# A change to a kernel

A Trainium2 kernel in raw Bass. Each change is traced through the code before it is run; then its result is given, and at the end why.

## The inputs

The reference program's inputs, by name, type and shape:

~~~text
x: float32 [8, 256, 128]
ctx_1024: float32 [8, 256, 128]
g_xattn: float32 [4]
g_ffn: float32 [4]
L0_xattn_Wq: float32 [128, 128]
L0_xattn_bq: float32 [128]
L0_xattn_Wk: float32 [128, 128]
L0_xattn_bk: float32 [128]
L0_xattn_Wv: float32 [128, 128]
L0_xattn_bv: float32 [128]
L0_xattn_Wo: float32 [128, 128]
L0_xattn_bo: float32 [128]
L0_ffn_Wr: float32 [128, 8]
L0_ffn_br: float32 [8]
L0_ffn_W_up: float32 [4, 128, 341]
L0_ffn_b_up: float32 [4, 341]
L0_ffn_W_down: float32 [8, 341, 128]
L0_ffn_b_down: float32 [8, 128]
L1_xattn_ln_gamma: float32 [128]
L1_xattn_ln_beta: float32 [128]
L1_xattn_w_q: float32 [128, 1024]
L1_xattn_w_kv: float32 [128, 2048]
L1_xattn_w_out: float32 [1024, 128]
L1_xattn_b_out: float32 [128]
L1_xattn_gate: float32 [1]
L1_ffn_W_fc: float32 [512, 128]
L1_ffn_ln_w: float32 [512]
L1_ffn_ln_b: float32 [512]
L1_ffn_W_proj: float32 [128, 512]
L2_xattn_Wq: float32 [128, 128]
L2_xattn_Wk: float32 [128, 128]
L2_xattn_Wv: float32 [128, 128]
L2_xattn_Wp: float32 [128, 128]
L2_xattn_bp: float32 [128]
L2_ffn_W1: float32 [8, 128, 512]
L2_ffn_b1: float32 [8, 512]
L2_ffn_W2: float32 [8, 512, 128]
L2_ffn_b2: float32 [8, 128]
L2_ffn_Wr: float32 [128, 8]
L2_ffn_br: float32 [8]
L3_xattn_W_proj: float32 [128, 128]
L3_xattn_b_proj: float32 [128]
L3_ffn_router_w: float32 [128, 8]
L3_ffn_up_w: float32 [8, 128, 512]
L3_ffn_down_w: float32 [8, 512, 128]
~~~

## The kernel

This version passes the check below. Parts that the changes do not touch are left out, as marked.

~~~python
import numpy as np
import concourse.bass as bass
from concourse import mybir
from contextlib import ExitStack
F32 = mybir.dt.float32
F32R = mybir.dt.float32r
BF16 = mybir.dt.bfloat16
I32 = mybir.dt.int32
ALU = mybir.AluOpType
ACT = mybir.ActivationFunctionType
AX = mybir.AxisListType
P = 128
B, S, D = 8, 256, 128
TPB = S // P
NT = B * TPB
H = 16
DH = D // H
HU = H // 2
# ... lines 19 to 21 left out
F = 512
# ... lines 23 to 30 left out
class Chip:
    def __init__(self, nc, ctx, arrays):
# ... lines 33 to 37 left out
        self.ident = sb("ident", [P, P])
# ... lines 39 to 49 left out
        self.banks = [ctx.enter_context(nc.psum_tensor(f"bank{i}", [P, 512], F32)) for i in range(8)]
    def sb(self, name, shape, dt=F32):
        return self.ctx.enter_context(self.nc.sbuf_tensor(name, shape, dt))
    def sem(self, name):
        return self.ctx.enter_context(self.nc.semaphore(name))
# ... lines 55 to 65 left out
def need(eng, sem, value):
    if value > 0:
        eng.wait_ge(sem, value)
# ... lines 69 to 72 left out
def start_block(c, weights, mask):
# ... lines 74 to 79 left out
    stats, rstd_ready, xn_ready, xT_ready, xnT_ready = (
        c.sem(s) for s in ("ln0_stats", "ln0_rstd", "ln0_xn", "ln0_xT", "ln0_xnT"))
    with ExitStack() as own:
# ... lines 83 to 87 left out
        xn = sb("ln0_xn_t", [P, 2, 4, D])
        with nc.Block() as block:
            @block.sync
            def _(sp):
# ... lines 92 to 95 left out
                for sem, dst, src in weights:
                    sp.dma_start(dst, src).then_inc(sem, 16)
# ... lines 98 to 101 left out
            def _(g):
# ... lines 103 to 110 left out
                g.tensor_copy(c.identb[:], c.ident[:]).then_inc(const, 1)
# ... lines 112 to 120 left out
            def _(act):
                act.wait_ge(gate_in, 32)
                act.activation(c.gates_t[:], c.gates_t[:], ACT.Tanh).then_inc(gate_t, 1)
                for q in range(4):
                    act.wait_ge(xT_ready, q + 1)
                    act.copy(c.xnT[:, 4 * q:4 * q + 4, :], c.banks[q][:, :]).then_inc(xnT_ready, 1)
            @block.vector
            def _(v):
# ... lines 129 to 135 left out
                def normalise(q):
                    v.wait_ge(stats, 2 * CH * (q + 1))
                    v.wait_ge(rstd_ready, 2 * (q + 1))
                    if q >= 2:
                        v.wait_ge(xT_ready, q - 1)
                    for t in range(CH * q, CH * (q + 1)):
                        v.tensor_scalar(xn[:, q % 2, t % CH, :], c.x[:, t, :], mv[:, t, 0:1], rstd[:, t:t + 1],
                                        ALU.subtract, ALU.mult).then_inc(xn_ready, 1)
# ... lines 144 to 149 left out
            def _(pe):
                pe.wait_ge(const, 4)
                for q in range(4):
                    pe.wait_ge(xn_ready, 4 * q + 4)
                    for t in range(4):
                        m = pe.transpose(c.banks[q][:, t * P:(t + 1) * P], xn[:, q % 2, t, :], c.ident[:])
                    m.then_inc(xT_ready, 1)
def banded_attention(c, L, w, gate):
    nc = c.nc
    W = P + WINDOW
# ... lines 160 to 166 stand in the diff
    pre = f"L{L}_"
    sem = lambda n: c.sublayer_sem(pre + n)
    (ct_in0, ct_in1, proj_q, proj_v, split_q, va_ready, stacked0, stacked1, n_ready, max_ready, shT_ready, sh_ready,
     shifted, t_ready, p_ready, pv_ready, o_ready, trT_ready, rc_ready, cn_ready, cnT_ready, cnT_copied,
     po_ready, resid, st_ready, mv_ready, rstd_ready, xn_ready, xT_ready, xnT_ready, zeroed, far_cut, banded,
# ... lines 172 to 180 left out
    with ExitStack() as own:
        sb = lambda n, s, d=F32: own.enter_context(nc.sbuf_tensor(pre + n, s, d))
        ct = sb("ct", [P, 2, S])
        parts = sb("parts", [P, 4, S], F32R)
# ... lines 185 to 188 left out
        mx = sb("mx", [P, 2, HU, TPB])
        sh = sb("sh", [HU, 2, 2, S], F32R)
        pt = sb("pt", [P, PR, TPB, W])
        os_ = sb("os", [P, 2, S])
        rc = sb("rc", [P, 2, TPB, 4])
        cn = sb("cn", [P, TPB, D])
        cnT = sb("cnT", [P, S])
        st = sb("st", [P, TPB, 6])
        ve = sb("ve", [P, TPB])
        xn = sb("xn", [P, TPB, D])
        batch = lambda b: slice(TPB * b, TPB * (b + 1))
        with nc.Block() as block:
            @block.sync
            def _(sp):
                def load_ctx(b):
                    if b >= 2:
                        sp.wait_ge(proj_v, b - 1)
                    sp.dma_start(ct[:, b % 2, :], c.a["ctxT"][:, b * S:(b + 1) * S]).then_inc(ct_in[b % 2], 16)
                def stack(u):
                    b, hf, r = u // 2, u % 2, u % RING
                    sp.wait_ge(split_q, 4 * (b + 1))
# ... lines 210 to 221 left out
                def shift(u):
                    sp.wait_ge(sh_ready, 2 * (u + 1))
                    sp.wait_ge(n_ready, (u + 1) * HU)
                    for k in range(2):
                        sp.dma_start(QS[SHIFT_ROW + k:SHIFT_ROW + k + 1, u % RING, :, :].bitcast(F32),
                                     sh[:, u % 2, k, :].bitcast(F32)).then_inc(shifted, 16)
# ... lines 228 to 239 left out
            def _(pe):
                def project_qk(b):
                    xs = c.xnT[:, TPB * b:TPB * (b + 1), :].rearrange("p t n -> p (t n)")
                    need(pe, split_q, 4 * b)
                    need(pe, sh_ready, 4 * (b - 1))
# ... lines 245 to 257 stand in the diff
                              start=True, stop=False, skip_group_check=True)
                def scores(u, h):
# ... lines 260 to 278 left out
                def pv(u, g):
# ... lines 280 to 282 left out
                    pe.wait_ge(va_ready, u // 2 + 1)
                    for t in range(TPB):
                        for j in range(4):
                            n = 4 * G + j
                            h = n % H
                            m = pe.matmul(OPB[32 * j:32 * j + 32, lo[t]:lo[t] + W], va[:, u // 2 % 3, t, h, :],
                                          pt[:, n % PR, t, :], start=(t == 0), stop=(t == 1),
                                          skip_group_check=True)
# ... lines 291 to 322 stand in the diff
                project_qk(0)
# ... lines 324 to 330 stand in the diff
                            scores(t, h)
                        if T:
                            scores_t(t - 2, h)
                        if h == 1:
# ... lines 335 to 366 stand in the diff
            def _(act):
                def split_q_high(b):
                    act.wait_ge(proj_q, b + 1)
# ... lines 370 to 378 stand in the diff
                    need(act, pv_ready, (n - PR) // 4 + 1)
                    src = TPS[n % 2][:, 0:TPB * W].rearrange("p (t n) -> p t n", t=TPB)
                    act.activation(pt[:, n % PR, :, :], src, ACT.Exp, scale=scale).then_inc(p_ready, 1)
                def copy_ctx(u, g):
                    G = 2 * u + g
                    act.wait_ge(pv_ready, G + 1)
                    need(act, trT_ready, G - 1)
                    act.copy(os_[:, G % 2, :], OPB[:, 0:S]).then_inc(o_ready, 1)
# ... lines 387 to 418 stand in the diff
                            split_k_high(t // 2 + 1)
            @block.gpsimd
            def _(g):
# ... lines 422 to 428 left out
                g.tensor_scalar(w["bo"], w["bo"], gate, None, ALU.mult).then_inc(gated_bias, 1)
                g.wait_ge(gated_bias, 1)
                for b in range(B):
                    xs = c.x[:, TPB * b:TPB * (b + 1), :]
# ... lines 433 to 449 left out
                for t in range(U + 6):
                    b5 = (t - 5) // 2
                    for h in range(HU):
                        n = (t - 2) * HU + h
                        if 0 <= n < U * HU:
# ... lines 455 to 461 stand in the diff
                v3 = lambda ap: ap.rearrange("p (t h d) -> p t h d", t=TPB, h=H)
# ... lines 463 to 471 stand in the diff
                    if b == 0:
                        v.wait_ge(zeroed, 1)
                    need(v, pv_ready, 4 * (b - 2))
# ... lines 475 to 483 stand in the diff
                    n = u * HU + h
# ... lines 485 to 487 left out
                    v.tensor_reduce(mx[:, u % 2, h, :], NPS[n % 2][:, 0:TPB * W].rearrange("p (t n) -> p t n", t=TPB),
                                    AX.X, ALU.max).then_inc(max_ready, 1)
# ... lines 490 to 503 stand in the diff
                    if G % 4 == 0:
                        need(v, cnT_ready, G // 4)
                    h0 = 4 * G % H
                    for t in range(TPB):
                        i = v.tensor_tensor(cn[:, t, h0 * DH:(h0 + 4) * DH].rearrange("p (j d) -> p j d", j=4),
                                            o4[:, t, :, 0:DH],
                                            rc[:, G % 2, t, :].rearrange("p (j a) -> p j a", a=1).broadcast_to([P, 4, DH]),
                                            ALU.mult)
                    i.then_inc(cn_ready, 1)
                def finish(b):
# ... lines 514 to 520 stand in the diff
                    v.wait_ge(st_ready, 2 * (b + 1))
                    for t in range(TPB):
                        v.bn_aggr(c.mv_all[:, TPB * b + t, :], st[:, t, :]).then_inc(mv_ready, 1)
                def normalise(b):
                    v.wait_ge(mv_ready, 2 * (b + 1))
                    v.wait_ge(rstd_ready, 2 * (b + 1))
                    need(v, xT_ready, b)
                    for t in range(TPB):
                        v.tensor_scalar(xn[:, t, :], c.x[:, TPB * b + t, :], c.mv_all[:, TPB * b + t, 0:1],
                                        c.rstd_all[:, TPB * b + t:TPB * b + t + 1],
                                        ALU.subtract, ALU.mult).then_inc(xn_ready, 1)
# ... lines 532 to 535 left out
                place_v(0)
                for r in range(1, RING):
# ... lines 538 to 562 stand in the diff
    NPS, TPS, PA, PB, OPB, MISC = c.banks[0:2], c.banks[2:4], c.banks[4], c.banks[5], c.banks[6], c.banks[7]
    U = 2 * B
    SHIFT_ROW = 3 * DH
    stack_loads = lambda u: 16 * (7 * (u // 2 + 1) - min(u // 2 + 1, RING // 2))
    pre = f"L{L}_"
    sem = lambda n: c.sublayer_sem(pre + n)
    (ct_in0, ct_in1, proj_q, proj_v, split_q, va_ready, stacked0, stacked1, n_ready, max_ready, shT_ready, sh_ready,
     shifted, t_ready, p_ready, pv_ready, o_ready, trT_ready, rc_ready, cn_ready, cnT_ready, cnT_copied,
     po_ready, resid, st_ready, mv_ready, rstd_ready, xn_ready, xT_ready, xnT_ready, zeroed, kf_ready, k_turned,
# ... lines 572 to 580 left out
    with ExitStack() as own:
        sb = lambda n, s, d=F32: own.enter_context(nc.sbuf_tensor(pre + n, s, d))
        ct = sb("ct", [P, 2, S])
        parts = sb("parts", [P, 4, S], F32R)
# ... lines 585 to 590 left out
        mx = sb("mx", [P, 2, HU, TPB])
        sh = sb("sh", [HU, 2, 2, S], F32R)
        pt = sb("pt", [P, PROBS, TPB, S])
        os_ = sb("os", [P, 2, S])
        rc = sb("rc", [P, 2, TPB, 4])
        cn = sb("cn", [P, TPB, D])
        cnT = sb("cnT", [P, S])
        st = sb("st", [P, TPB, 6])
        ve = sb("ve", [P, TPB])
        xn = sb("xn", [P, TPB, D])
        batch = lambda b: slice(TPB * b, TPB * (b + 1))
        with nc.Block() as block:
            @block.sync
            def _(sp):
                def load_ctx(b):
                    if b >= 2:
                        sp.wait_ge(proj_v, b - 1)
                    sp.dma_start(ct[:, b % 2, :], c.a["ctxT"][:, b * S:(b + 1) * S]).then_inc(ct_in[b % 2], 16)
                def stack(u):
                    b, hf, r = u // 2, u % 2, u % RING
                    sp.wait_ge(split_q, 4 * (b + 1))
# ... lines 612 to 623 left out
                def shift(u):
                    sp.wait_ge(sh_ready, 2 * (u + 1))
                    sp.wait_ge(n_ready, (u + 1) * HU)
                    for k in range(2):
                        sp.dma_start(QS[SHIFT_ROW + k:SHIFT_ROW + k + 1, u % RING, :, :].bitcast(F32),
                                     sh[:, u % 2, k, :].bitcast(F32)).then_inc(shifted, 16)
# ... lines 630 to 644 left out
            def _(pe):
                def project_qk(b):
                    xs = c.xnT[:, TPB * b:TPB * (b + 1), :].rearrange("p t n -> p (t n)")
                    need(pe, split_q, 4 * b)
                    need(pe, sh_ready, 4 * (b - 1))
                    if b >= 1:
                        pe.wait_ge(va_ready, b)
# ... lines 652 to 656 left out
                def project_v(b):
                    pe.wait_ge(k_turned, 2 * b + 2)
                    for t in range(TPB):
                        tok = ct[:, b % 2, t * P:(t + 1) * P]
                        pe.matmul(PB[:, t * D:(t + 1) * D], tok, w["WvT"], start=True, stop=True)
                        m = pe.matmul(PB[:, (2 + t) * D:(3 + t) * D], tok, w["WvTs"], start=True, stop=True)
                    m.then_inc(proj_v, 1)
# ... lines 664 to 681 left out
                def pv(u, g):
                    G = 2 * u + g
                    pe.wait_ge(p_ready, 4 * (G + 1))
                    need(pe, o_ready, G)
                    pe.wait_ge(va_ready, u // 2 + 1)
                    for t in range(TPB):
                        for j in range(4):
                            n = 4 * G + j
                            h = n % H
                            m = pe.matmul(OPB[32 * j:32 * j + 32, 0:S], va[:, u // 2 % 3, t, h, :],
                                          pt[:, n % PROBS, t, :], start=(t == 0), stop=(t == 1))
                    m.then_inc(pv_ready, 1)
                def turn_max(u):
                    pe.wait_ge(max_ready, (u + 1) * HU)
                    pe.wait_ge(va_ready, min(B, (u + 1) // 2 + 1 + (u + 1) % 2))
                    for t in range(TPB):
                        m = pe.transpose(PB[0:HU, t * P:(t + 1) * P], mx[:, u % 2, :, t], c.ident[:])
                    m.then_inc(shT_ready, 1)
                def turn_ctx(u, g):
                    G = 2 * u + g
                    pe.wait_ge(o_ready, G + 1)
                    need(pe, cn_ready, G)
                    for t in range(TPB):
                        m = pe.transpose(MISC[:, t * P:(t + 1) * P], os_[:, G % 2, t * P:(t + 1) * P], c.ident[:])
                    m.then_inc(trT_ready, 1)
                def turn_normed(b):
                    pe.wait_ge(cn_ready, 4 * (b + 1))
                    for t in range(TPB):
                        m = pe.transpose(MISC[:, t * P:(t + 1) * P], cn[:, t, :], c.ident[:])
                    m.then_inc(cnT_ready, 1)
                def out(b):
                    pe.wait_ge(cnT_copied, b + 1)
                    for t in range(TPB):
                        m = pe.matmul(MISC[:, t * D:(t + 1) * D], cnT[:, t * P:(t + 1) * P], w["WoT"],
                                      start=True, stop=True)
                    m.then_inc(po_ready, 1)
                def turn_ln(b):
                    pe.wait_ge(xn_ready, 2 * (b + 1))
                    for t in range(TPB):
                        m = pe.transpose(MISC[:, t * P:(t + 1) * P], xn[:, t, :], c.ident[:])
                    m.then_inc(xT_ready, 1)
                for s, all_loads in w["loaded"]:
                    pe.wait_ge(s, all_loads)
                project_qk(0)
                project_v(0)
                for t in range(U + 6):
                    N, T, T3 = t < U, 0 <= t - 2 < U, 0 <= t - 3 < U
                    b4, b5 = (t - 4) // 2, (t - 5) // 2
                    for h in range(HU):
                        if N:
                            scores(t, h)
                        if T:
                            scores_t(t - 2, h)
                        if h == 1:
                            if 0 <= t - 1 < U:
                                turn_max(t - 1)
                            if T3:
                                pv(t - 3, 1)
                        if h == 2 and t % 2 == 1 and 0 <= b5 < B:
                            pe.wait_ge(cn_ready, min(2 * t - 5, 2 * U))
                            turn_ln(b5)
                        if h == 3 and T3:
                            if t % 2 == 1 and b5 >= 0:
                                pe.wait_ge(xnT_ready, b5 + 1)
                            turn_ctx(t - 3, 1)
                        if h == 4 and t % 2 == 0 and 0 <= b4 < B:
                            turn_normed(b4)
                        if h == 5 and T:
                            pv(t - 2, 0)
                        if h == 5 and t % 2 == 0 and t // 2 + 1 < B:
                            project_qk(t // 2 + 1)
                        if h == 6 and t % 2 == 0 and 0 <= b4 < B:
                            out(b4)
                        if h == 7 and t % 2 == 0 and t // 2 + 1 < B:
                            project_v(t // 2 + 1)
                        if h == 7 and T:
                            if t % 2 == 0 and b4 >= 0:
                                pe.wait_ge(resid, b4 + 1)
                            if t % 2 == 1:
                                need(pe, cn_ready, 2 * (t - 3) + 2)
                            turn_ctx(t - 2, 0)
            @block.scalar
            def _(act):
                def split_q_high(b):
                    act.wait_ge(proj_q, b + 1)
# ... lines 767 to 769 left out
                    act.activation(parts[:, 0, :], PA[:, 0:S], ACT.Identity, bias=w["bq"]).then_inc(split_q, 1)
                def split_k_high(b):
                    act.wait_ge(kf_ready, b + 1)
                    act.copy(parts[:, 2, :], kf[:, 2, :]).then_inc(split_q, 1)
                def exps(u, h):
                    n = u * HU + h
                    act.wait_ge(t_ready, n + 1)
                    need(act, pv_ready, (n - PROBS) // 4 + 1)
                    src = TPS[n % 2][:, :].rearrange("p (t n) -> p t n", t=TPB)
                    act.activation(pt[:, n % PROBS, :, :], src, ACT.Exp, scale=scale).then_inc(p_ready, 1)
                def copy_ctx(u, g):
                    G = 2 * u + g
                    act.wait_ge(pv_ready, G + 1)
                    need(act, trT_ready, G - 1)
                    act.copy(os_[:, G % 2, :], OPB[:, 0:S]).then_inc(o_ready, 1)
                def copy_normed(b):
                    act.wait_ge(cnT_ready, b + 1)
                    need(act, po_ready, b)
                    act.copy(cnT[:], MISC[:, 0:S]).then_inc(cnT_copied, 1)
                def copy_ln(b):
                    act.wait_ge(xT_ready, b + 1)
                    act.copy(c.xnT[:, TPB * b:TPB * (b + 1), :].rearrange("p t n -> p (t n)"),
                             MISC[:, 0:S]).then_inc(xnT_ready, 1)
                for s, all_loads in w["loaded"]:
                    act.wait_ge(s, all_loads)
                split_q_high(0)
                split_k_high(0)
                for t in range(U + 6):
                    T, T3 = 0 <= t - 2 < U, 0 <= t - 3 < U
                    b4, b5 = (t - 4) // 2, (t - 5) // 2
# ... lines 800 to 815 left out
            def _(g):
# ... lines 817 to 823 left out
                g.tensor_scalar(w["bo"], w["bo"], gate, None, ALU.mult).then_inc(gated_bias, 1)
                g.wait_ge(gated_bias, 1)
                for b in range(B):
                    xs = c.x[:, batch(b), :]
# ... lines 828 to 835 left out
            def _(v):
                def split_low(b):
                    v.wait_ge(proj_q, b + 1)
                    v.wait_ge(split_q, 4 * b + 1)
                    v.tensor_tensor(kf[:, 0, :], PA[:, S:2 * S], w["cosT"], ALU.mult).then_inc(k_turned, 1)
                    v.tensor_tensor(kf[:, 1, :], PB[:, 0:S], w["sinT"], ALU.mult).then_inc(k_turned, 1)
                    v.wait_ge(k_turned, 2 * b + 2)
                    if b >= 1:
                        v.wait_ge(split_q, 4 * b)
                    v.tensor_tensor(kf[:, 2, :], kf[:, 0, :], kf[:, 1, :], ALU.add).then_inc(kf_ready, 1)
                    v.wait_ge(split_q, 4 * b + 2)
                    v.scalar_tensor_tensor(parts[:, 1, :], PA[:, 0:S], w["bq"], parts[:, 0, :].bitcast(F32),
                                           ALU.add, ALU.subtract).then_inc(split_q, 1)
                    v.wait_ge(kf_ready, b + 1)
                    v.tensor_tensor(parts[:, 3, :], kf[:, 2, :], parts[:, 2, :].bitcast(F32),
                                    ALU.subtract).then_inc(split_q, 1)
                def place_v(b):
# ... lines 853 to 856 left out
                    dst = va[:, b % 3, :, :, 0:DH]
# ... lines 858 to 864 left out
                    i.then_inc(va_ready, 1)
# ... lines 866 to 872 left out
                def shift(u):
                    v.wait_ge(shT_ready, u + 1)
                    need(v, shifted, 32 * (u - 1))
                    v.tensor_scalar(sh[:, u % 2, 0, :], PB[0:HU, 0:S], -1.0, None, ALU.mult).then_inc(sh_ready, 1)
                    v.wait_ge(sh_ready, 2 * u + 1)
                    v.scalar_tensor_tensor(sh[:, u % 2, 1, :], PB[0:HU, 0:S], -1.0,
                                           sh[:, u % 2, 0, :].bitcast(F32), ALU.mult, ALU.subtract).then_inc(sh_ready, 1)
                def norm_ctx(u, g):
                    G = 2 * u + g
                    v.wait_ge(trT_ready, G + 1)
                    o4 = MISC[:, 0:S].rearrange("p (t j k) -> p t j k", t=TPB, j=4)
                    need(v, cn_ready, G - 1)
                    v.reciprocal(rc[:, G % 2], o4[:, :, :, DH]).then_inc(rc_ready, 1)
                    v.wait_ge(rc_ready, G + 1)
                    if G % 4 == 0:
                        need(v, cnT_ready, G // 4)
                    h0 = 4 * G % H
                    for t in range(TPB):
                        i = v.tensor_tensor(cn[:, t, h0 * DH:(h0 + 4) * DH].rearrange("p (j d) -> p j d", j=4),
# ... lines 892 to 894 left out
                    i.then_inc(cn_ready, 1)
                def finish(b):
                    v.wait_ge(po_ready, b + 1)
                    v.wait_ge(biased, b + 1)
                    xs = c.x[:, TPB * b:TPB * (b + 1), :].rearrange("p t n -> p (t n)")
                    v.scalar_tensor_tensor(xs, MISC[:, 0:S], gate, xs, ALU.mult, ALU.add).then_inc(resid, 1)
                    v.wait_ge(resid, b + 1)
                    for t in range(TPB):
                        v.bn_stats(st[:, t, :], c.x[:, TPB * b + t, :]).then_inc(st_ready, 1)
                    v.wait_ge(st_ready, 2 * (b + 1))
                    for t in range(TPB):
                        v.bn_aggr(c.mv_all[:, TPB * b + t, :], st[:, t, :]).then_inc(mv_ready, 1)
                def normalise(b):
                    v.wait_ge(mv_ready, 2 * (b + 1))
                    v.wait_ge(rstd_ready, 2 * (b + 1))
                    need(v, xT_ready, b)
                    for t in range(TPB):
                        v.tensor_scalar(xn[:, t, :], c.x[:, TPB * b + t, :], c.mv_all[:, TPB * b + t, 0:1],
                                        c.rstd_all[:, TPB * b + t:TPB * b + t + 1],
                                        ALU.subtract, ALU.mult).then_inc(xn_ready, 1)
# ... lines 915 to 921 left out
                for t in range(U + 6):
                    N, T, T3 = t < U, 0 <= t - 2 < U, 0 <= t - 3 < U
                    b4, b5 = (t - 4) // 2, (t - 5) // 2
# ... lines 925 to 941 left out
def layer_norm_tail(c, own, pre):
    nc = c.nc
    sb = lambda n, s, d=F32: own.enter_context(nc.sbuf_tensor(pre + n, s, d))
    return dict(st=sb("st", [P, 4, 6]), mv=sb("mv", [P, 4, 2]), ve=sb("ve", [P, 4]), rstd=sb("rstd", [P, 4]),
                xn=sb("xn", [P, 4, D]))
def ffn(c, L, w, F, tgate, per_group, act_f, rule, double=None, store=None):
# ... lines 948 to 956 left out
    UB, YB, GB, LB = c.banks[0:4], c.banks[4:6], c.banks[6], c.banks[7]
# ... lines 958 to 961 left out
    (lg_ready, step, search_step, exp_done, pe_step, gates_ready, up_ready, h_ready, y_ready, added, gT_ready,
     gT_copied, bias_ready, bias_added, st_ready, mv_ready, rstd_ready, xn_ready, xT_ready, xnT_ready) = (sem(n) for n in (
# ... lines 964 to 966 left out
    with ExitStack() as own:
# ... lines 968 to 979 left out
        st, mv, ve, rstd, xn = (ln[k] for k in ("st", "mv", "ve", "rstd", "xn"))
# ... lines 981 to 1001 left out
        with nc.Block() as block:
            @block.tensor
            def _(pe):
# ... lines 1005 to 1058 left out
                def turn_ln(q):
                    pe.wait_ge(xn_ready, CH * (q + 1))
                    if w["b2"] is not None:
                        pe.wait_ge(bias_added, NC)
                    need(pe, xnT_ready, q)
                    for t in range(CH):
                        m = pe.transpose(LB[:, t * P:(t + 1) * P], xn[:, t, :], c.ident[:])
                    m.then_inc(xT_ready, 1)
# ... lines 1067 to 1138 left out
            def _(v):
# ... lines 1140 to 1219 left out
                def biases(q):
# ... lines 1221 to 1224 left out
                    xs = c.x[:, CH * q:CH * (q + 1), :].rearrange("p t n -> p (t n)")
# ... lines 1226 to 1233 left out
                def normalise(q, n, src):
                    v.wait_ge(mv_ready, CH * (n + 1))
                    v.wait_ge(rstd_ready, 2 * (n + 1))
                    need(v, xT_ready, q)
                    for t in range(CH):
                        v.tensor_scalar(xn[:, t, :], src(t), mv[:, t, 0:1], rstd[:, t:t + 1], ALU.subtract,
                                        ALU.mult).then_inc(norm_sem(n), 1)
# ... lines 1241 to 1279 left out
def first_ffn(c, w, tgate):
# ... lines 1281 to 1292 left out
     down_ready, y_copied, y_stored0, y_stored1, added, st_ready, mv_ready, rstd_ready, xn_ready, xT_ready, xnT_ready) = (
# ... lines 1294 to 1302 left out
    XB, UB, TB, YB, LB = c.banks[0], c.banks[1:3], c.banks[3:5], c.banks[5:7], c.banks[7]
    GB = c.banks[6]
    size = lambda k: min(CH, NTL - CH * k)
    with ExitStack() as own:
# ... lines 1307 to 1312 left out
        gate = sb("gate", [P, NT])
# ... lines 1314 to 1334 left out
        bias = sb("bias", [2, E * (F + D)], F32R)
# ... lines 1336 to 1346 left out
        xn = sb("xn", [P, CH, D])
        b8 = lambda ap: ap.rearrange("p (t a) -> p t a", a=1).broadcast_to([P, NT, E])
        e8 = lambda ap: ap.rearrange("p (a e) -> p a e", a=1).broadcast_to([P, NT, E])
        with nc.Block() as block:
# ... lines 1351 to 1401 left out
            def _(pe):
# ... lines 1403 to 1423 left out
                def up(i):
# ... lines 1425 to 1433 left out
                    U = UB[i % 2][:, :]
# ... lines 1435 to 1570 left out
                def normalise(q):
                    v.wait_ge(rstd_ready, 2 * (q + 1))
                    need(v, xT_ready, q)
                    for t in range(CH):
                        v.tensor_scalar(xn[:, t, :], c.x[:, CH * q + t, :], mv[:, t, 0:1], rstd[:, t:t + 1],
                                        ALU.subtract, ALU.mult).then_inc(xn_ready, 1)
# ... lines 1577 to 1594 left out
    dst = c.xnT[:, 4 * q:4 * (q + 1), :].rearrange("p t n -> p (t n)")
# ... lines 1596 to 1599 left out
def ternary_ffn(c, w, tgate):
# ... lines 1601 to 1609 left out
     y_ready, y_copied, yT_ready, added, st2_ready, mv2_ready, rs2_ready, xn_ready, xT_ready, xnT_ready) = (
# ... lines 1611 to 1614 left out
    UB, HB, YB, TB, LB = c.banks[0:2], c.banks[2:4], c.banks[4], c.banks[5], c.banks[6]
# ... lines 1616 to 1622 left out
        bias = sb("bias", [P, 1])
# ... lines 1624 to 1635 left out
        st, mv, ve, rstd, xn = (ln[k] for k in ("st", "mv", "ve", "rstd", "xn"))
# ... lines 1637 to 1679 left out
                def turn_ln(q):
                    pe.wait_ge(xn_ready, CH * (q + 1))
                    need(pe, xnT_ready, q)
                    for t in range(CH):
                        m = pe.transpose(LB[:, t * P:(t + 1) * P], xn[:, t, :], c.ident[:])
                    m.then_inc(xT_ready, 1)
# ... lines 1686 to 1808 left out
def wide_attention(c, w, gate, next_loads):
# ... lines 1810 to 1814 left out
    NPS, TRS, QKB, VB, OB, MISC = c.banks[0:2], c.banks[2:4], c.banks[4], c.banks[5], c.banks[6], c.banks[7]
# ... lines 1816 to 1819 left out
     xn_ready, xT_ready, xnT_ready) = (sem(n) for n in (
         "ctx_loaded0", "ctx_loaded1", "zeroed", "gate_ready", "qk_projected", "split_high", "split_low",
         "scores_ready", "max_ready", "exp_ready", "recip_ready", "probs_normed0", "probs_normed1", "probs_turned", "probsT_even", "probsT_odd",
         "pv_ready", "ctx_copied", "v_projected", "v_ready", "out_ready", "resid_ready", "ln_stats", "ln_mv",
         "ln_rstd", "ln_xn", "ln_xT", "ln_xnT"))
# ... lines 1825 to 1829 left out
        ct = sb("ct", [P, 2, S])
# ... lines 1831 to 1835 left out
        tok = [sb("tokens_" + n, [P, 2, 2, S], F32R) for n in ("h", "l")]
# ... lines 1837 to 1848 left out
        xn = sb("xn", [P, TPB, D])
# ... lines 1850 to 1877 left out
                def project_v(b, i):
                    t, half = divmod(i, 2)
                    need(pe, v_ready, 4 * b + i)
                    wait_split(b, 4)
                    split_product(VB[:, :], [x[:, b % 2, 1, t * P:(t + 1) * P] for x in tok],
                                  [x[:, half * 512:(half + 1) * 512] for x in split_w["Wv"]]).then_inc(vp_ready, 1)
# ... lines 1884 to 1904 left out
                def pv(m):
                    b, p = divmod(m, NP)
                    pe.wait_ge(pt_even, m + 1)
                    pe.wait_ge(pt_odd, m + 1)
                    need(pe, o_ready, m)
                    pe.wait_ge(v_ready, 4 * (b + 1))
                    for k in range(TPB):
                        for s in range(2):
                            h = 2 * p + s
                            i = pe.matmul(OB[W64 * s:W64 * (s + 1), 0:S], vv[:, b % 2, k, h * W64:(h + 1) * W64],
                                          pt[:, (2 * m + s) % 4, k, :], start=(k == 0), stop=(k == 1))
                    i.then_inc(pv_ready, 1)
                def out(b):
                    pe.wait_ge(o_ready, NP * (b + 1))
                    need(pe, xnT_ready, b)
                    for t in range(TPB):
                        o = MISC[:, t * D:(t + 1) * D]
                        for p in range(NP):
                            pe.matmul(o, oT[:, b % 2, p, t * P:(t + 1) * P], w["Wo"][:, p * D:(p + 1) * D],
                                      start=(p == 0), stop=False)
                        i = pe.matmul(o, c.ones[0:1, :], w["bo"], start=False, stop=True)
                    i.then_inc(po_ready, 1)
                def turn_ln(b):
                    pe.wait_ge(xn_ready, 2 * (b + 1))
                    for t in range(TPB):
                        i = pe.transpose(MISC[:, t * P:(t + 1) * P], xn[:, t, :], c.ident[:])
                    i.then_inc(xT_ready, 1)
# ... lines 1932 to 2202 left out
        experts3.update(br=None, b1=None, b2=None)
# ... lines 2204 to 2206 left out
        att3.update(WkT=att3["WqT"], bq=0.0, bk=0.0, bv=None, mask=mask)
# ... lines 2208 to 2295 left out
~~~

## The check

Each version is built for the chip and then run in the instruction-level simulator with its race detector on. The run must end, and the outputs must be finite and agree with the reference within bounds. A version can fail by a data race, a semaphore race, a deadlock, NaN or inf, wrong values, a read of memory that it has not written, or a refusal by the build. The simulator fills memory that was never written with NaN and refuses most reads of bytes that still belong to an earlier tile.

## Change 1, to the kernel above

~~~diff
--- before.py
+++ after.py
@@ -160,7 +160,7 @@
     PR = 8
     lo = [0, S - W]
     scale = float(1.0 / np.sqrt(DH))
-    NPS, TPS, PA, PB, OPB, MISC = c.banks[0:2], c.banks[2:4], c.banks[4], c.banks[5], c.banks[6], c.banks[7]
+    NPS, TPS, PAB, TOK, OPB, CTX = c.banks[0:2], c.banks[2:4], c.banks[4], c.banks[5][:, 0:S], c.banks[6], c.banks[7][:, 0:S]
     U = 2 * B
     SHIFT_ROW = 3 * DH
     stack_loads = lambda u: 16 * (7 * (u // 2 + 1) - min(u // 2 + 1, RING // 2))
@@ -245,13 +245,17 @@
                     if b >= 1:
                         pe.wait_ge(va_ready, b)
                     pe.wait_ge(ct_in[b % 2], 16 * (b // 2 + 1))
-                    pe.matmul(PA[:, 0:S], w["WqT"], xs, start=True, stop=True)
-                    m = pe.matmul(PA[:, S:2 * S], w["WkT"], ct[:, b % 2, :], start=True, stop=True)
+                    pe.matmul(PAB[:, 0:S], w["WqT"], xs, start=True, stop=True)
+                    m = pe.matmul(PAB[:, S:2 * S], w["WkT"], ct[:, b % 2, :], start=True, stop=True)
                     m.then_inc(proj_q, 1)
                 def project_v(b):
+                    if b == 0:
+                        pe.wait_ge(split_q, 4)
+                    else:
+                        pe.wait_ge(sh_ready, 2 * (2 * b - 1))
                     for t in range(TPB):
                         tok = ct[:, b % 2, t * P:(t + 1) * P]
-                        m = pe.matmul(PB[:, t * D:(t + 1) * D], tok, w["WvT"], start=True, stop=True)
+                        m = pe.matmul(PAB[:, t * D:(t + 1) * D], tok, w["WvT"], start=True, stop=True)
                     m.then_inc(proj_v, 1)
                 def put_mask(bank):
                     pe.matmul(bank[:, 0:TPB * W], c.identb[:], w["mask"][:].rearrange("p t n -> p (t n)"),
@@ -291,32 +295,37 @@
                     m.then_inc(pv_ready, 1)
                 def turn_max(u):
                     pe.wait_ge(max_ready, (u + 1) * HU)
-                    pe.wait_ge(va_ready, min(B, (u + 1) // 2 + 1 + (u + 1) % 2))
-                    for t in range(TPB):
-                        m = pe.transpose(PB[0:HU, t * P:(t + 1) * P], mx[:, u % 2, :, t], c.ident[:])
+                    need(pe, sh_ready, 2 * u)
+                    if u % 2 == 0:
+                        pe.wait_ge(split_q, 4 * min(B, u // 2 + 2))
+                    else:
+                        pe.wait_ge(va_ready, min(B, (u + 1) // 2 + 1))
+                    for t in range(TPB):
+                        m = pe.transpose(PAB[0:HU, t * P:(t + 1) * P], mx[:, u % 2, :, t], c.ident[:])
                     m.then_inc(shT_ready, 1)
                 def turn_ctx(u, g):
                     G = 2 * u + g
                     pe.wait_ge(o_ready, G + 1)
                     need(pe, cn_ready, G)
                     for t in range(TPB):
-                        m = pe.transpose(MISC[:, t * P:(t + 1) * P], os_[:, G % 2, t * P:(t + 1) * P], c.ident[:])
+                        m = pe.transpose(CTX[:, t * P:(t + 1) * P], os_[:, G % 2, t * P:(t + 1) * P], c.ident[:])
                     m.then_inc(trT_ready, 1)
                 def turn_normed(b):
                     pe.wait_ge(cn_ready, 4 * (b + 1))
-                    for t in range(TPB):
-                        m = pe.transpose(MISC[:, t * P:(t + 1) * P], cn[:, t, :], c.ident[:])
+                    need(pe, xnT_ready, b)
+                    for t in range(TPB):
+                        m = pe.transpose(TOK[:, t * P:(t + 1) * P], cn[:, t, :], c.ident[:])
                     m.then_inc(cnT_ready, 1)
                 def out(b):
                     pe.wait_ge(cnT_copied, b + 1)
                     for t in range(TPB):
-                        m = pe.matmul(MISC[:, t * D:(t + 1) * D], cnT[:, t * P:(t + 1) * P], w["WoT"],
+                        m = pe.matmul(TOK[:, t * D:(t + 1) * D], cnT[:, t * P:(t + 1) * P], w["WoT"],
                                       start=True, stop=True)
                     m.then_inc(po_ready, 1)
                 def turn_ln(b):
                     pe.wait_ge(xn_ready, 2 * (b + 1))
                     for t in range(TPB):
-                        m = pe.transpose(MISC[:, t * P:(t + 1) * P], xn[:, t, :], c.ident[:])
+                        m = pe.transpose(TOK[:, t * P:(t + 1) * P], xn[:, t, :], c.ident[:])
                     m.then_inc(xT_ready, 1)
                 for s, all_loads in w["loaded"]:
                     pe.wait_ge(s, all_loads)
@@ -324,7 +333,7 @@
                 project_v(0)
                 for t in range(U + 6):
                     N, T, T3 = t < U, 0 <= t - 2 < U, 0 <= t - 3 < U
-                    b4, b5, b6 = (t - 4) // 2, (t - 5) // 2, (t - 6) // 2
+                    b4, b5 = (t - 4) // 2, (t - 5) // 2
                     even = t % 2 == 0
                     for h in range(HU):
                         if N:
@@ -335,32 +344,24 @@
                             if 0 <= t - 1 < U:
                                 turn_max(t - 1)
                             if T3:
-                                if not even and b5 >= 0:
-                                    pe.wait_ge(cnT_copied, b5 + 1)
                                 turn_ctx(t - 3, 0)
+                            if not even and 0 <= b5 < B:
+                                out(b5)
                         if h == 3:
                             if T3:
                                 pv(t - 3, 1)
-                            if not even and 0 <= b5 < B:
-                                pe.wait_ge(cn_ready, min(2 * t - 5, 2 * U))
-                                out(b5)
-                            if even and 0 <= b6 < B:
-                                pe.wait_ge(cn_ready, min(2 * t - 5, 2 * U))
-                                turn_ln(b6)
+                            if not even and (t + 1) // 2 < B:
+                                project_v((t + 1) // 2)
                         if h == 5:
                             if T3:
-                                if not even and b5 >= 0:
-                                    pe.wait_ge(resid, b5 + 1)
-                                if even and b6 >= 0:
-                                    pe.wait_ge(xnT_ready, b6 + 1)
                                 turn_ctx(t - 3, 1)
                             if even and t // 2 + 1 < B:
                                 project_qk(t // 2 + 1)
+                        if h == 6 and even and 0 <= b4 < B:
+                            turn_normed(b4)
                         if h == 7:
-                            if even and 0 <= b4 < B:
-                                turn_normed(b4)
-                            if even and t // 2 + 1 < B:
-                                project_v(t // 2 + 1)
+                            if not even and 0 <= b5 < B:
+                                turn_ln(b5)
                             if T:
                                 pv(t - 2, 0)
             @block.scalar
@@ -370,9 +371,9 @@
                     if b >= 1:
                         act.wait_ge(stacked[0], stack_loads(2 * b - 2))
                         act.wait_ge(stacked[1], stack_loads(2 * b - 1))
-                    act.activation(parts[:, 0, :], PA[:, 0:S], ACT.Identity, bias=w["bq"]).then_inc(split_q, 1)
+                    act.activation(parts[:, 0, :], PAB[:, 0:S], ACT.Identity, bias=w["bq"]).then_inc(split_q, 1)
                 def split_k_high(b):
-                    act.activation(parts[:, 2, :], PA[:, S:2 * S], ACT.Identity, bias=w["bk"]).then_inc(split_q, 1)
+                    act.activation(parts[:, 2, :], PAB[:, S:2 * S], ACT.Identity, bias=w["bk"]).then_inc(split_q, 1)
                 def exps(u, h):
                     n = u * HU + h
                     act.wait_ge(t_ready, n + 1)
@@ -387,32 +388,31 @@
                 def copy_normed(b):
                     act.wait_ge(cnT_ready, b + 1)
                     need(act, po_ready, b)
-                    act.copy(cnT[:], MISC[:, 0:S]).then_inc(cnT_copied, 1)
+                    act.copy(cnT[:], TOK).then_inc(cnT_copied, 1)
                 def copy_ln(b):
                     act.wait_ge(xT_ready, b + 1)
                     act.copy(c.xnT[:, TPB * b:TPB * (b + 1), :].rearrange("p t n -> p (t n)"),
-                             MISC[:, 0:S]).then_inc(xnT_ready, 1)
+                             TOK).then_inc(xnT_ready, 1)
                 for s, all_loads in w["loaded"]:
                     act.wait_ge(s, all_loads)
                 split_q_high(0)
                 split_k_high(0)
                 for t in range(U + 6):
                     T, T3 = 0 <= t - 2 < U, 0 <= t - 3 < U
-                    b5, b6 = (t - 5) // 2, (t - 6) // 2
+                    b4, b6 = (t - 4) // 2, (t - 6) // 2
                     even = t % 2 == 0
                     for h in range(HU):
-                        if T:
-                            exps(t - 2, h)
                         if h == 0:
                             if T3:
                                 copy_ctx(t - 3, 0)
-                            if not even and 0 <= b5 < B:
-                                copy_normed(b5)
-                        if h == 4:
-                            if T3:
-                                copy_ctx(t - 3, 1)
                             if even and 0 <= b6 < B:
                                 copy_ln(b6)
+                        if h == 4 and T3:
+                            copy_ctx(t - 3, 1)
+                        if h == 7 and even and 0 <= b4 < B:
+                            copy_normed(b4)
+                        if T:
+                            exps(t - 2, h)
                         if h == 5 and even and t // 2 + 1 < B:
                             split_q_high(t // 2 + 1)
                         if h == 6 and even and t // 2 + 1 < B:
@@ -455,7 +455,7 @@
                             band_far(n)
                         if 0 <= n - 1 < U * HU:
                             band_near(n - 1)
-                        if h == 6 and t % 2 == 1 and 0 <= b5 < B:
+                        if h == 4 and t % 2 == 1 and 0 <= b5 < B:
                             rstds(b5)
             @block.vector
             def _(v):
@@ -463,9 +463,9 @@
                 def split_low(b):
                     v.wait_ge(proj_q, b + 1)
                     v.wait_ge(split_q, 4 * b + 2)
-                    v.scalar_tensor_tensor(parts[:, 1, :], PA[:, 0:S], w["bq"], parts[:, 0, :].bitcast(F32),
+                    v.scalar_tensor_tensor(parts[:, 1, :], PAB[:, 0:S], w["bq"], parts[:, 0, :].bitcast(F32),
                                            ALU.add, ALU.subtract).then_inc(split_q, 1)
-                    v.scalar_tensor_tensor(parts[:, 3, :], PA[:, S:2 * S], w["bk"],
+                    v.scalar_tensor_tensor(parts[:, 3, :], PAB[:, S:2 * S], w["bk"],
                                            parts[:, 2, :].bitcast(F32), ALU.add, ALU.subtract).then_inc(split_q, 1)
                 def place_v(b):
                     v.wait_ge(proj_v, b + 1)
@@ -475,9 +475,9 @@
                     dst = va[:, b % 3, :, :, 0:DH]
                     for t in range(TPB):
                         if w["bv"] is None:
-                            i = v.tensor_copy(dst[:, t], v3(PB[:, 0:S])[:, t])
+                            i = v.tensor_copy(dst[:, t], v3(PAB[:, 0:S])[:, t])
                         else:
-                            i = v.tensor_tensor(dst[:, t], v3(PB[:, 0:S])[:, t],
+                            i = v.tensor_tensor(dst[:, t], v3(PAB[:, 0:S])[:, t],
                                                 w["bv"].rearrange("p (h d) -> p h d", h=H), ALU.add)
                     i.then_inc(va_ready, 1)
                 def maxima(u, h):
@@ -490,14 +490,14 @@
                 def shift(u):
                     v.wait_ge(shT_ready, u + 1)
                     need(v, shifted, 32 * (u - 1))
-                    v.tensor_scalar(sh[:, u % 2, 0, :], PB[0:HU, 0:S], -1.0, None, ALU.mult).then_inc(sh_ready, 1)
+                    v.tensor_scalar(sh[:, u % 2, 0, :], PAB[0:HU, 0:S], -1.0, None, ALU.mult).then_inc(sh_ready, 1)
                     v.wait_ge(sh_ready, 2 * u + 1)
-                    v.scalar_tensor_tensor(sh[:, u % 2, 1, :], PB[0:HU, 0:S], -1.0,
+                    v.scalar_tensor_tensor(sh[:, u % 2, 1, :], PAB[0:HU, 0:S], -1.0,
                                            sh[:, u % 2, 0, :].bitcast(F32), ALU.mult, ALU.subtract).then_inc(sh_ready, 1)
                 def norm_ctx(u, g):
                     G = 2 * u + g
                     v.wait_ge(trT_ready, G + 1)
-                    o4 = MISC[:, 0:S].rearrange("p (t j k) -> p t j k", t=TPB, j=4)
+                    o4 = CTX.rearrange("p (t j k) -> p t j k", t=TPB, j=4)
                     need(v, cn_ready, G - 1)
                     v.reciprocal(rc[:, G % 2], o4[:, :, :, DH]).then_inc(rc_ready, 1)
                     v.wait_ge(rc_ready, G + 1)
@@ -514,7 +514,7 @@
                     v.wait_ge(po_ready, b + 1)
                     v.wait_ge(biased, b + 1)
                     xs = c.x[:, TPB * b:TPB * (b + 1), :].rearrange("p t n -> p (t n)")
-                    v.scalar_tensor_tensor(xs, MISC[:, 0:S], gate, xs, ALU.mult, ALU.add).then_inc(resid, 1)
+                    v.scalar_tensor_tensor(xs, TOK, gate, xs, ALU.mult, ALU.add).then_inc(resid, 1)
                     v.wait_ge(resid, b + 1)
                     for t in range(TPB):
                         v.bn_stats(st[:, t, :], c.x[:, TPB * b + t, :]).then_inc(st_ready, 1)
@@ -538,25 +538,26 @@
                     v.memset(KS[:, r].bitcast(F32), 1.0).then_inc(k_cleared, 1)
                 for t in range(U + 6):
                     N, T3 = t < U, 0 <= t - 3 < U
-                    b5, b6 = (t - 5) // 2, (t - 6) // 2
+                    b5 = (t - 5) // 2
                     even = t % 2 == 0
                     for h in range(HU):
-                        if h == 1 and even and 0 <= b6 < B:
-                            normalise(b6)
                         if N:
                             maxima(t, h)
-                        if h == 1 and 0 <= t - 1 < U:
-                            shift(t - 1)
-                        if h == 2 and T3:
-                            norm_ctx(t - 3, 0)
-                        if h == 4 and not even and 0 <= b5 < B:
+                        if h == 1:
+                            if 0 <= t - 1 < U:
+                                shift(t - 1)
+                            if T3:
+                                norm_ctx(t - 3, 0)
+                        if h == 2 and not even and 0 <= b5 < B:
                             finish(b5)
-                        if h == 6 and T3:
+                        if h == 5 and T3:
                             norm_ctx(t - 3, 1)
+                        if h == 6 and not even and 0 <= b5 < B:
+                            normalise(b5)
                         if h == 6 and even and t // 2 + 1 < B:
                             split_low(t // 2 + 1)
-                        if h == 7 and even and t // 2 + 1 < B:
-                            place_v(t // 2 + 1)
+                        if h == 4 and not even and (t + 1) // 2 < B:
+                            place_v((t + 1) // 2)
 def roped_attention(c, L, w, gate, next_loads):
     nc = c.nc
     scale = float(1.0 / np.sqrt(DH))
~~~

### Trace

1. The hunks in order.
- Names: `PA` becomes `PAB` (bank 4), `PB` is dropped, `TOK` is bank 5 columns 0:256, and `CTX` is bank 7 columns 0:256.
- PE helpers: `project_v` writes bank 4 behind new waits on `split_q`/`sh_ready`. `turn_max` writes bank 4 with three waits. `turn_ctx` uses bank 7. `turn_normed`, `out` and `turn_ln` use bank 5, with a new `need(pe, xnT_ready, b)`.
- PE loop: `out(b5)` moves to odd h=1, `project_v((t+1)//2)` to odd h=3, `turn_normed` to even h=6, `turn_ln(b5)` to odd h=7. Five waits go.
- ACT: the bank names change, copies precede `exps`, `copy_normed(b4)` is at even h=7 and `copy_ln(b6)` at even h=0.
- Pool: `rstds` moves from h=6 to h=4, odd.
- DVE: bank names change; `norm_ctx` is at h=1 and 5, `finish` at odd h=2, `place_v` at odd h=4, `normalise` at odd h=6.

2. Names and operands. Do any old names survive? The PE, ACT and DVE loops are printed whole, and `b6` is used only in ACT, where it is defined, as is `b4`. `TOK` and `CTX` are sliced access patterns of shape [128,256], so `TOK[:, t*P:(t+1)*P]`, `CTX.rearrange(...)` and `act.copy(cnT[:], TOK)` work on them. PSUM is read by ACT and DVE only and written by PE in fp32. Legal.

3. Bank 4 at the start. `project_qk(0)` writes 0:512; `project_v(0)` then waits `split_q` 4, all four split reads. Could DVE stand at `place_v(0)` before `split_low(0)`? That would deadlock. Lines 532-535 are left out. After `place_v(0)` come only the memsets and the loop, whose first `split_low` is for b=1. `stack` waits `split_q` 4 for b=0, which the passing version meets, so `split_low(0)` must stand before `place_v(0)`. ACT raises its two before its loop. No cycle.

4. Bank 4, first trips.
- t=0, h=5: `project_qk(1)` waits `split_q` 4 and `va_ready` 1, so V(0) has been read. ACT splits at h=5,6 and DVE at h=6, giving `split_q` 8.
- t=1, h=1: `turn_max(0)` waits `max_ready` 8 and `split_q` 4*min(8,2)=8. The write follows all four reads. `shift(0)` gives `sh_ready` 2.
- t=1, h=3: `project_v(1)` waits 2*(2-1)=2, both reads of shift(0). `place_v(1)` at DVE h=4 gives `va_ready` 2.
- t=2, h=1: `turn_max(1)` waits `sh_ready` 2 and `va_ready` min(8,2)=2. `shift(1)` gives 4.
- t=2, h=5: `project_qk(2)` waits `split_q` 8, `sh_ready` 4, `va_ready` 2.

Every write follows the previous tenant's last read.

5. Bank 4, middle and last. For b=5: `project_qk(5)` at t=8 waits `sh_ready` 16 (shifts 0 to 7). `turn_max(8)` at t=9 waits `split_q` 4*min(8,6)=24. `project_v(5)` waits `sh_ready` 18 (shift 8). `turn_max(9)` waits `va_ready` 6. At the end, t=13 gives `project_v(7)`, and t=15 gives index 8, refused by `< B`. `turn_max(14)` waits `split_q` 32 and `sh_ready` 28; `turn_max(15)` waits `va_ready` 8 and `sh_ready` 30. All reachable. Each matmul here is a closed group (`start=True, stop=True`) with no partial sum left open, so clearing the has_written bits of the bank harms nothing.

6. V operands. Does `ct[:, b % 2]` still hold batch b when V is projected later? `load_ctx(b+2)` waits `proj_v` b+1, which only `project_v(b)` supplies, and K(b) precedes it on PE. `place_v(b)` needs `pv_ready` 4*(b-2). For b=5, t=9, that is 12, meaning G through 11, u through 5, exactly the users of batch 2 in slot 2. `pv(5,1)` stands at t=8, h=3, earlier than this wait. Both buffers hold.

7. Could SP now deadlock on `load_ctx`, as V(b) moved from t=2b-2, h=7 to t=2b-1, h=3? It now needs `scores(2b-1,0..3)` and `scores_t(2b-3,...)`, hence `stack(2b-1)` and `shift(2b-3)`. The SP issue order is in left-out lines 228-239. The printed waits form no cycle by themselves; this stays a residual risk.

8. Bank 5, b=0. PE `turn_normed(0)` is at t=4, h=6, waiting `cn_ready` 4, from `norm_ctx(1,1)` at DVE h=5. ACT `copy_normed(0)` is at h=7. `out(0)` at t=5, h=1 waits `cnT_copied` 1, so that read has finished. `finish(0)` reads at DVE h=2. `turn_ln(0)` at h=7 waits `xn_ready` 2, whose chain is `resid`, `st_ready`, `mv_ready`, `rstd_ready`; hence `finish` has read the bank. `copy_ln(0)` is at t=6, h=0. `turn_normed(1)` at t=6, h=6 waits `xnT_ready` 1. The removed MISC waits have no remaining object. The last batch runs at t=18, 19 and 20, within range 22.

9. Bank 7. Only `turn_ctx` writes and `norm_ctx` reads. `turn_ctx(G)` waits `cn_ready` G, so G-1's reads are over, even across t: G=2 at t=4 needs `norm_ctx(0,1)` from t=3. Is `cn` overwritten early? `norm_ctx` for G=4 at t=5 needs `cnT_ready` 1, from t=4. `cnT` is guarded by `po_ready` b. Ordered.

10. Cycles in an even step, t=4. ACT h=4 `copy_ctx(1,1)` waits `pv_ready` 4 from PE h=3. That `pv(1,1)` needs the Pool bands of probs 15; `band_near(15)` follows `band_far(16)`, which presumably needs `exps(2,0)` (Pool wait lines left out). ACT h=0 has `copy_ctx(1,0)` first, whose `pv(1,0)` is at PE t=3, h=7, needing only exps through (1,4). Then PE h=5 `turn_ctx`, DVE h=5, PE h=6, ACT h=7 follow in turn. PE h=6 needs exps only through (2,4), already issued. No instruction waits for one behind its waiter.

11. Cycles in an odd step, t=5. PE h=1 `out(0)` needs ACT t=4, h=7. DVE h=2 `finish` needs `po_ready`; Pool h=4 `rstds` needs `mv_ready`; DVE h=4 `place_v(3)` needs PE h=3, which needs `pv(2,1)` and `sh_ready` 10 from DVE h=1. DVE h=6 `normalise` needs Pool h=4, and PE h=7 `turn_ln` needs DVE h=6. At t=6, ACT h=0 `copy_ln(0)` then opens `exps(4,0)`, which nothing in `turn_ln`'s chain needs. Pool blocked in `rstds` delays only the bands issued from h=5 on, while PE `pv(3,0)` comes after `turn_ln`. Forward only.

12. Single buffers on DVE. `xn` is rewritten by `normalise(b)` after `need(v, xT_ready, b)`. `st` is rewritten by the next `finish` only after `normalise` waited `mv_ready`, so the aggregates had completed. `rc` and `sh` keep their waits. `copy_ln(b)` writes `xnT` batch b long after `project_qk(b)` read it, through `proj_q` and later chains.

13. Weighing. The riskiest new access is `project_v` writing bank 4 between two maxima transposes; it closes on `pe.wait_ge(sh_ready, 2 * (2 * b - 1))` before, and `va_ready` `(u+1)//2+1` after. No fault was found. What remains is the unseen SP order. The forecast is a pass.

Verdict before the run: it passes the check (chance of passing: 88 in 100).

### Result

The version passed the check. It also gave the right result on a Trainium2 chip.

## Why change 1 passed

A near version failed with a data race:

~~~text
PsumBankConflict: PSUM bank conflict (core 0): DVE READ(bank7) and the earlier PE WRITE(bank7) both use PSUM bank 7, partitions 0-31, and nothing orders them: the earlier instruction is PE instruction #274 and engine DVE is only synchronized with PE instructions through #272.
Prior Instruction I-873 :  PE Matmult out=[dt.float32@bank7_set+384:[[512, 128], [1, 128]]] in=[dt.float32@att0_WoT_set:[[128, 128], [1, 128]], dt.float32@L0_cnT_set+128:[[256, 128], [1, 128]]] start_tensor_calc=True stop_tensor_calc=True tile_size=(128, 128) tile_position=(0, 0)  update:S[L0_out_ready]++1
[cut]
~~~

From that version to this one (the hunks that bear on the fault; 13 others are left out):

~~~diff
--- before.py
+++ after.py
@@ -161,6 +161,5 @@
     lo = [0, S - W]
     scale = float(1.0 / np.sqrt(DH))
-    NPS, TPS, PA, PB, OPB = c.banks[0:2], c.banks[2:4], c.banks[4], c.banks[5], c.banks[6]
-    CTX, TOK = c.banks[7][:, 0:S], c.banks[7][:, S:2 * S]
+    NPS, TPS, PAB, TOK, OPB, CTX = c.banks[0:2], c.banks[2:4], c.banks[4], c.banks[5][:, 0:S], c.banks[6], c.banks[7][:, 0:S]
     U = 2 * B
     SHIFT_ROW = 3 * DH
@@ -247,11 +246,15 @@
                         pe.wait_ge(va_ready, b)
                     pe.wait_ge(ct_in[b % 2], 16 * (b // 2 + 1))
-                    pe.matmul(PA[:, 0:S], w["WqT"], xs, start=True, stop=True)
-                    m = pe.matmul(PA[:, S:2 * S], w["WkT"], ct[:, b % 2, :], start=True, stop=True)
+                    pe.matmul(PAB[:, 0:S], w["WqT"], xs, start=True, stop=True)
+                    m = pe.matmul(PAB[:, S:2 * S], w["WkT"], ct[:, b % 2, :], start=True, stop=True)
                     m.then_inc(proj_q, 1)
                 def project_v(b):
+                    if b == 0:
+                        pe.wait_ge(split_q, 4)
+                    else:
+                        pe.wait_ge(sh_ready, 2 * (2 * b - 1))
                     for t in range(TPB):
                         tok = ct[:, b % 2, t * P:(t + 1) * P]
-                        m = pe.matmul(PB[:, t * D:(t + 1) * D], tok, w["WvT"], start=True, stop=True)
+                        m = pe.matmul(PAB[:, t * D:(t + 1) * D], tok, w["WvT"], start=True, stop=True)
                     m.then_inc(proj_v, 1)
                 def put_mask(bank):
@@ -293,7 +296,11 @@
                 def turn_max(u):
                     pe.wait_ge(max_ready, (u + 1) * HU)
-                    pe.wait_ge(va_ready, min(B, (u + 1) // 2 + 1 + (u + 1) % 2))
-                    for t in range(TPB):
-                        m = pe.transpose(PB[0:HU, t * P:(t + 1) * P], mx[:, u % 2, :, t], c.ident[:])
+                    need(pe, sh_ready, 2 * u)
+                    if u % 2 == 0:
+                        pe.wait_ge(split_q, 4 * min(B, u // 2 + 2))
+                    else:
+                        pe.wait_ge(va_ready, min(B, (u + 1) // 2 + 1))
+                    for t in range(TPB):
+                        m = pe.transpose(PAB[0:HU, t * P:(t + 1) * P], mx[:, u % 2, :, t], c.ident[:])
                     m.then_inc(shT_ready, 1)
                 def turn_ctx(u, g):
@@ -341,6 +348,9 @@
                             if not even and 0 <= b5 < B:
                                 out(b5)
-                        if h == 3 and T3:
-                            pv(t - 3, 1)
+                        if h == 3:
+                            if T3:
+                                pv(t - 3, 1)
+                            if not even and (t + 1) // 2 < B:
+                                project_v((t + 1) // 2)
                         if h == 5:
                             if T3:
~~~

Attention has one PSUM bank fewer than its tenants would like, so two kinds of data must share one, and the rule is by bank. The PSUM skill page says two engines on one bank and quadrant collide even at disjoint columns.

The near version put `CTX` and `TOK` in halves of bank 7. Its message names a PE write at `bank7_set+384`, second half, from `out`, updating `L0_out_ready`. DVE was synchronized only through #272, while `out` issued #274. The pair is likely `norm_ctx(t - 3, 0)` reading `CTX` against `out(b5)`, issued right after `turn_ctx(t - 3, 0)` at odd h=1: `trT_ready` covers the transposes and nothing later. The DVE read is not named by its source line.

Here `TOK` is `c.banks[5][:, 0:S]` and `CTX` is `c.banks[7][:, 0:S]`, so the two never meet. Bank 5 is free because the V product and the maxima transposes moved to bank 4, where the change could most easily have broken. Each new tenant waits for the last reader of the old one: `pe.wait_ge(split_q, 4)` before V(0), `pe.wait_ge(split_q, 4 * min(B, u // 2 + 2))` before the even maxima, `pe.wait_ge(sh_ready, 2 * (2 * b - 1))` before each later V, `va_ready` before the odd maxima (for the last two maxima, where the previous tenant is the maxima before, `need(pe, sh_ready, 2 * u)`), and `need(pe, sh_ready, 4 * (b - 1))` before the next Q and K (for b=1, where the previous tenant is V(0), `va_ready` 1).

The trace in hindsight. The forecast was right. Steps 4, 5, 8 and 9 decided it: every handover of banks 4, 5 and 7 was followed to its wait, and the recount gives 8, 2, 2 for the first trips and 16, 24, 18, 6 for batch 5. Step 3 inferred the place of `split_low(0)` from left-out lines, step 7 left the SP order open, and step 10 presumed the Pool waits. The pass settles these for the simulator; the chip run gave the right result as well. Step 9 says only `turn_ctx` writes bank 7, which is what the near version lacked, though the trace did not contrast it with a shared bank.

To carry over. When PSUM tenants are regrouped, list every writer and reader per bank rather than per column range, and check that each tenant's first write is ordered after the previous tenant's last read on another engine, for instance by a wait on that read's own semaphore or on one whose chain follows it.
